# A change to a kernel

A Trainium2 kernel in raw Bass. Each change is traced through the code before it is run; then its result is given, and at the end why.

## The inputs

The reference program's inputs, by name, type and shape:

~~~text
x: float32 [4, 1024, 512]
ctx_1024: float32 [4, 64, 512]
fside_Bx16xSxS2_0: float32 [4, 16, 1024, 64]
L0_xattn_wq: float32 [512, 1024]
L0_xattn_bq: float32 [1024]
L0_xattn_wk: float32 [512, 1024]
L0_xattn_bk: float32 [1024]
L0_xattn_wv: float32 [512, 1024]
L0_xattn_bv: float32 [1024]
L0_xattn_wo: float32 [1024, 512]
L0_xattn_bo: float32 [512]
L0_xattn_ln_g: float32 [512]
L0_xattn_ln_b: float32 [512]
L1_xattn_ln1_g: float32 [512]
L1_xattn_ln1_b: float32 [512]
L1_xattn_ln2_g: float32 [512]
L1_xattn_ln2_b: float32 [512]
L1_xattn_ln3_g: float32 [512]
L1_xattn_ln3_b: float32 [512]
L1_xattn_a1_wq: float32 [512, 512]
L1_xattn_a1_wk: float32 [512, 512]
L1_xattn_a1_wv: float32 [512, 512]
L1_xattn_a1_wo: float32 [512, 512]
L1_xattn_a1_bo: float32 [512]
L1_xattn_a2_wq: float32 [512, 512]
L1_xattn_a2_wk: float32 [512, 512]
L1_xattn_a2_wv: float32 [512, 512]
L1_xattn_a2_wo: float32 [512, 512]
L1_xattn_a2_bo: float32 [512]
L1_xattn_ff_w1: float32 [512, 4096]
L1_xattn_ff_b1: float32 [4096]
L1_xattn_ff_w2: float32 [2048, 512]
L1_xattn_ff_b2: float32 [512]
L1_xattn_d_q1: float32 [1]
L1_xattn_d_k1: float32 [1]
L1_xattn_d_v1: float32 [1]
L1_xattn_d_w1: float32 [1]
L1_xattn_d_q2: float32 [1]
L1_xattn_d_k2: float32 [1]
L1_xattn_d_v2: float32 [1]
L1_xattn_d_w2: float32 [1]
~~~

## The kernel

This version passes the check below. Parts that the changes do not touch are left out, as marked.

~~~python
from contextlib import ExitStack
import concourse.bass as bass
from concourse import mybir
F32 = mybir.dt.float32
F32R = mybir.dt.float32r
BF16 = mybir.dt.bfloat16
FP16 = mybir.dt.float16
ALU = mybir.AluOpType
ACT = mybir.ActivationFunctionType
AX = mybir.AxisListType.X
P = 128
B, S, D = 4, 1024, 512
# ... lines 13 to 22 left out
FT = FF // P
# ... lines 24 to 32 left out
LARGEST = 3.0e38
# ... lines 34 to 97 left out
def block_order():
    order, slot = [], {}
    for b in range(B):
        first = [(NC * b + c, name) for c in range(NC) for name in ("M0", "N0", "M1", "N1", "q1", "k1", "v1")]
        later = [(NC * b + c, name) for c in range(NC) for name in ("o1", "q2", "o2")]
# ... lines 103 to 114 left out
KEPT = {"q1": 0, "k1": 1, "v1": 2, "o1": 3, "q2": 4, "o2": 5}
PREP = ["o1", "q2", "o2"]
PREP_IN = {0: "o1", 1: "q2"}
PREP_SLOTS = range(12, 20, 2)
# ... lines 119 to 124 left out
def bank_fills():
# ... lines 126 to 132 left out
    for b in range(B):
# ... lines 134 to 142 left out
        for n in range(NC * b, NC * b + NC):
            fills += [("s1", n, u, 2 * ((u + n) % 2)) for u in range(UNITS)]
# ... lines 145 to 151 left out
            fills += [("o2", n, t, (4, 5, 2, 3)[t]) for t in range(NT)]
# ... lines 153 to 170 left out
GROUP_DMAS = {"M": 1, "N": 4}
STAGED = 4
class Signal:
    def __init__(self, sem, keys, by=1):
        self.sem = sem
        self.value = {key: by * (n + 1) for n, key in enumerate(keys)}
    def at(self, key):
        return self.value[key]
def build(nc, a, out):
    ctx = ExitStack()
    with ctx:
        def sb(name, shape, dt=F32):
            return ctx.enter_context(nc.sbuf_tensor(name, shape, dt))
        def sem(name):
            return ctx.enter_context(nc.semaphore(name))
        def signal(name, keys, by=1):
            return Signal(sem(name), keys, by)
        def scope(items):
            with ExitStack() as s:
                return [s.enter_context(nc.sbuf_tensor(n, sh, dt)) for n, sh, dt in items]
        def dram(name, shape, dt=F32):
            return nc.dram_tensor(name, shape, dt, kind="Internal").ap()
        kept = dram("kept", (6, 2, P, 2048))
        mixed = dram("mixed", (16, P, 2048))
        pieces = dram("pieces", (PIECES, 2, P, 1024))
        crows = dram("crows", (B, P, H * SC))
        k2s = dram("k2s", (P, HG, B * SC), BF16)
        v2s = dram("v2s", (B * SC, D), BF16)
        rows = {n: sb(f"row_{n}", [P, a[n].shape[0]]) for n in
                ("L0_xattn_bo", "L0_xattn_ln_g", "L0_xattn_ln_b", "L1_xattn_a1_bo", "L1_xattn_a2_bo", "L1_xattn_ff_b2")}
        cols = {n: sb(f"col_{n}", [P, a[n].shape[0] // P]) for n in
                ("L0_xattn_bq", "L0_xattn_bk", "L0_xattn_bv", "L1_xattn_ln1_g", "L1_xattn_ln1_b", "L1_xattn_ln2_g",
                 "L1_xattn_ln2_b", "L1_xattn_ln3_g", "L1_xattn_ln3_b", "L1_xattn_ff_b1")}
        deltas = ("L1_xattn_d_q1", "L1_xattn_d_k1", "L1_xattn_d_v1", "L1_xattn_d_w1",
                  "L1_xattn_d_q2", "L1_xattn_d_k2", "L1_xattn_d_v2", "L1_xattn_d_w2")
        delta = sb("delta", [P, 8])
        inv = sb("inv", [P, 8])
        scale = sb("scale", [P, 2])
        nscale = sb("nscale", [P, 2])
        unit_v = sb("unit_v", [P, 2])
        bk8 = sb("bk8", [P, PAIRS])
        rounder = sb("rounder", [P, 1])
        ident = sb("ident", [P, P])
        ident16 = sb("ident16", [P, P], FP16)
        stats = sb("stats", [P, NT, 6])
        mv = sb("mv", [P, NT, 2])
        ve = sb("ve", [P, NT])
        rstd = sb("rstd", [P, NT])
        mhalf = sb("mhalf", [P, NT])
# ... lines 220 to 226 stand in the diff
        rec1 = sb("rec1", [P, 8])
        k2 = sb("k2", [P, HG, 4 * SC], BF16)
        v2 = sb("v2", [P, PAIRS, 2 * DH], BF16)
        (k2q, v2q) = scope([("k2q", [P, HG, B * SC], BF16), ("v2q", [P, 2, D], BF16)])
        (bq_hi, bq_lo, raw0, raw1, raw2, ps_hi0, ps_hi1, ps_lo0, ps_lo1, ctx_sb, ctxT_hi, ctxT_lo, k0_hi, k0_lo, v0_hi, v0_lo,
         wq_hi, wq_lo, st0, st1, st2, st3, crow_all) = scope(
            [(f"bq_{part}", [P, PAIRS, P], F32R) for part in ("hi", "lo")] + [(f"raw{i}", [P, 4, 512], F32) for i in range(N_RAW)]
            + [(f"ps_hi{i}", [P, 4, 512], F32R) for i in range(2)] + [(f"ps_lo{i}", [P, 4, 512], F32R) for i in range(2)]
            + [("ctx_sb", [P, 2, D], F32), ("ctxT_hi", [P, KT, B * SC], F32R), ("ctxT_lo", [P, KT, B * SC], F32R)]
            + [(f"{n}0_{part}", [P, PAIRS, B * SC], F32R) for n in "kv" for part in ("hi", "lo")]
            + [(f"wq_{part}", [P, PAIRS, D], F32R) for part in ("hi", "lo")]
            + [(f"st{i}", [P, 4, 512], F32) for i in range(STAGED)] + [("crow_all", [P, B, H * SC], F32)])
        raw, ps_hi, ps_lo = [raw0, raw1, raw2], [ps_hi0, ps_hi1], [ps_lo0, ps_lo1]
        st, pq = [st0, st1, st2, st3], [ctx_sb[:, i, :] for i in range(2)]
        x = sb("x", [P, 3 * NT, D])
        q1, k1 = [sb("q1_even", [P, HG, CH], BF16)], [sb("k1_even", [P, HG, CH], BF16)]
        fourth = scope([("fw_hi3", [P, 1024], F32R), ("fw_lo3", [P, 1024], F32R)])
        q1.append(sb("q1_odd", [P, HG, CH], BF16))
        k1.append(sb("k1_odd", [P, HG, CH], BF16))
        v1 = sb("v1", [P, KEYT, D], BF16)
        ht_hi = sb("ht_hi", [P, KT, CH], F32R)
        ht_lo = sb("ht_lo", [P, KT, CH], F32R)
        h3_hi = sb("h3_hi", [P, KT, CH], F32R)
        h3_lo = sb("h3_lo", [P, KT, CH], F32R)
        w0_hi = sb("w0_hi", [P, 4, 512], F32R)
        (mixed0,) = scope([("mixed0", [P, 4, 512], F32)])
        w0_lo = sb("w0_lo", [P, 4, 512], F32R)
        (prep_raw, prep_hi, prep_lo) = scope([("prep_raw", [P, 4, 512], F32), ("prep_hi", [P, 4, 512], F32R),
                                              ("prep_lo", [P, 4, 512], F32R)])
        u_hi = sb("u_hi", [P, 4, CH], F32R)
        u_lo = sb("u_lo", [P, 4, CH], F32R)
        gate = sb("gate", [P, 4, CH])
        w2_hi, w2_lo = scope([("w2_hi", [P, 4, 512], F32R), ("w2_lo", [P, 4, 512], F32R)])
        (_, mixed2) = scope([("pad_mixed2", [P, 4, 512], F32), ("mixed2", [P, 4, 512], F32)])
        fw_hi, fw_lo = [], []
        unsplit = scope([(f"unsplit{i}", [P, 1024], F32) for i in range(2 * F_RING)])[1::2]
        for i in range(F_RING):
            fw_hi.append(sb(f"fw_hi{i}", [P, 1024], F32R))
            fw_lo.append(sb(f"fw_lo{i}", [P, 1024], F32R))
        fw_hi.append(fourth[0])
        fw_lo.append(fourth[1])
        (_, w1_hi, w1_lo) = scope([("pad_w1", [P, 28 * 256], F32), ("w1_hi", [P, 4, 512], F32R), ("w1_lo", [P, 4, 512], F32R)])
        (_, mixed1) = scope([("pad_mixed1", [P, 36 * 256], F32), ("mixed1", [P, 4, 512], F32)])
        (z,) = scope([("z", [P, NT, D], F32)])
        bufs = scope([(f"e0_{i}", [P, 8, SC], F32) for i in range(4)]
                     + [("p0_hi0", [P, CH], F32R), ("p0_hi1", [P, CH], F32R), ("p0_lo0", [P, CH], F32R), ("p0_lo1", [P, CH], F32R)]
                     + [(f"fbias{i}", [P, 8, SC], F32) for i in range(3)] + [("crow", [P, H * SC], F32)])
        e0, p0_hi, p0_lo, fbias, crow = bufs[0:4], bufs[4:6], bufs[6:8], bufs[8:11], bufs[11]
        (_, qt0, qt1) = scope([("pad_qt", [P, NT, D], F32), ("qt0", [P, CH], F32), ("qt1", [P, CH], F32)])
        qt = [qt0, qt1]
        NE, NH = 5, 3
        bufs = scope([(f"e1_{i}", [P, S], F32) for i in range(NE)] + [(f"w1b_{i}", [P, S], FP16) for i in range(NH)]
                     + [(f"w1T_{i}", [P, KEYT, P], BF16) for i in range(8)] + [("q1_turned", [P, HG, CH], BF16)])
        e1, w1b, w1T, q1_turned = bufs[:NE], bufs[NE:NE + NH], bufs[NE + NH:-1], bufs[-1]
# ... lines 281 to 285 left out
        psum = ctx.enter_context(nc.psum_tensor("psum", [P, 8, 512], F32))
# ... lines 287 to 291 left out
        emptied = [sem(f"emptied{i}") for i in range(8)]
# ... lines 293 to 297 left out
        bq_ready = sem("bq_ready")
        shifted = signal("shifted", [("k0", q) for q in range(4)] + [("v0", q) for q in range(4)])
        ctxT_hi_done = signal("ctxT_hi_done", range(2))
        wq_hi_done = signal("wq_hi_done", range(PAIRS))
        group_stored = [sem(f"group_stored{i}") for i in range(STAGED)]
        mixed_blocks = [key for key in BLOCKS if split_on_chip(key)]
        block_hi_done = signal("block_hi_done", [(*key, k) for key in mixed_blocks for k in range(4)])
        block_lo_done = signal("block_lo_done", [(*key, k) for key in mixed_blocks for k in range(4)])
        small_stored = signal("small_stored", ["crow", "k2s", "v2s"], 16)
        kv2_rounded = signal("kv2_rounded", [("k2", 0), ("k2", 1), ("v2", 0), ("v2", 1)])
        prep_loaded = signal("prep_loaded", PREP, 16)
        prep_hi_done = signal("prep_hi_done", PREP)
        prep_lo_done = signal("prep_lo_done", PREP)
        prep_kept = sem("prep_kept")
        raw_piece_loaded = [signal(f"raw_piece_loaded{i}", [v for v in range(PIECES) if PIECE_SLOT[0, v] == i], 16)
                            for i in range(F_RING)]
        piece_hi_done = signal("piece_hi_done", range(PIECES))
        piece_lo_done = signal("piece_lo_done", range(PIECES))
        piece_kept = [signal(f"piece_kept{i}", [v for v in range(PIECES) if PIECE_SLOT[0, v] == i], 32) for i in range(F_RING)]
        x_loaded = [signal(f"x_loaded{i}", [n for n in chunks if n % 3 == i], 16) for i in range(3)]
        out_stored = [signal(f"out_stored{i}", [n for n in chunks if n % 3 == i], 16) for i in range(3)]
        w_loaded = [sem(f"w_loaded{i}") for i in range(3)]
        f_loaded = [sem(f"f_loaded{i}") for i in range(F_RING + 1)]
        fbias_loaded = [sem(f"fbias_loaded{i}") for i in range(3)]
        batch_loaded = signal("batch_loaded", range(B), 7 * 16)
        q1_turned_loaded = signal("q1_turned_loaded", range(CHUNKS), 32)
        p0_used = signal("p0_used", [(n, i) for n in chunks for i in range(NT)])
        w1T_used = signal("w1T_used", [(n, g) for n in chunks for g in range(UNITS // 4) if g % 4 < 3])
        xhi_done = signal("xhi_done", [(n, k) for n in chunks for k in range(KT)])
        fbias_ready = signal("fbias_ready", [(n, i) for n in chunks for i in range(STEPS0)])
        s0_ready = signal("s0_ready", [(n, i) for n in chunks for i in range(STEPS0)])
        e0_done = signal("e0_done", [(n, i) for n in chunks for i in range(STEPS0)])
        sum0_ready = signal("sum0_ready", [(n, i) for n in chunks for i in range(STEPS0)])
        p0_ready = signal("p0_ready", [(n, i) for n in chunks for i in range(STEPS0)])
        phi_done = signal("phi_done", [(n, i) for n in chunks for i in range(STEPS0)])
        batches = [range(NC * b, NC * b + NC) for b in range(B)]
        norms = [(j, n, t) for ns in batches for part in ((0, 1), (2, 3)) for n in ns
                 for js in ((part,) if part[0] == 0 else ((2,), (3,))) for t in range(NT) for j in js]
        var_ready = signal("var_ready", norms)
        rstd_ready = signal("rstd_ready", norms)
        z_keys = [(j, n, t) for ns in batches for part in ((1,), (2, 3)) for n in ns for j in part for t in range(NT)]
        z_ready = signal("z_ready", z_keys)
        bias_added = signal("bias_added", [key for ns in batches for part in (("bo",), ("a1_bo", "a2_bo", "ff_b2"))
                                           for n in ns for key in [(row, n) for row in part]])
        hi_done = signal("hi_done", [key for ns in batches for keys in (
            [[("h1T", n, k) for k in range(KT)] for n in ns],
            [[("a1", n, hg) for hg in range(HG)] + [("h2T", n, k) for k in range(KT)]
             + [("a2", n, t) for t in range(NT)] + [("h3T", n, k) for k in range(KT)] for n in ns]) for ks in keys for key in ks])
        rounded = signal("rounded", [key for ns in batches for keys in (
# ... lines 347 to 353 stand in the diff
        e2_done = signal("e2_done", [(n, t) for n in chunks for t in range(NT)])
        sum2_ready = signal("sum2_ready", [(n, t) for n in chunks for t in range(NT)])
        scaled2 = signal("scaled2", [(n, t) for n in chunks for t in range(NT)])
        w2_ready = signal("w2_ready", [(n, t) for n in chunks for t in range(NT)])
        up_steps = [(n, j, i) for n in chunks for j in range(4) for i in range(4)]
        gelu_done = signal("gelu_done", [(n, j) for n in chunks for j in range(4)])
        u_hi_done = signal("u_hi_done", up_steps)
        u_lo_done = signal("u_lo_done", up_steps)
        step = sem("step")
        def bank_of(key):
            return FILL[key][0]
        def bank(i):
            return psum[:, i, :]
        def wait_filled(eng, key):
            i, n = FILL[key]
            eng.wait_ge(filled[i], n + 1)
        def wait_emptied(eng, key):
            i, n = FILL[key]
            eng.wait_ge(emptied[i], n + 1)
        def wait_block(eng, key):
            eng.wait_ge(w_loaded[SLOT[key]], LANDED[key])
        def wait_block_used(eng, key):
            n, name = key
            if name == "N0":
                eng.wait_ge(p0_used.sem, p0_used.at((n, NT - 1)))
            else:
                last = {"M0": ("s0", n, NT - 1), "M1": ("s0", n, STEPS0 - 1), "N1": ("o0", n, NT - 1)}
                wait_filled(eng, last.get(name, (name, n, 3)))
        def wait_prep_kept(eng, name):
            eng.wait_ge(prep_kept, 32 * (PREP.index(name) + 1))
        def wait_group_stored(eng, g):
            dmas = sum(GROUP_DMAS[GROUPS[i][0]] for i in range(g % STAGED, g + 1, STAGED))
            eng.wait_ge(group_stored[g % STAGED], 16 * dmas)
        def wait_piece(eng, n, v):
            if n == 0:
                eng.wait_ge(piece_lo_done.sem, piece_lo_done.at(v))
            else:
                eng.wait_ge(f_loaded[PIECE_SLOT[n, v]], 32 * PIECE_NTH[n, v])
        def wait_piece_kept(eng, v):
            kept_in = piece_kept[PIECE_SLOT[0, v]]
            eng.wait_ge(kept_in.sem, kept_in.at(v))
        def first_in_S(n):
            return NC * A_SLOTS if begins_in_A(n - 1) else 0
        def first_in_M(n):
            return first_in_S(n) + S_SLOTS
        def xs(n, t):
            return x[:, n % 3 * NT + t, :]
        def by_batch(bank_ap):
            return bank_ap.rearrange("p (m b s) -> p b m s", m=2, b=B)
# ... lines 403 to 405 left out
        SOURCE = {"k0a": ("L0_xattn_wk", 0, 0), "k0b": ("L0_xattn_wk", 0, 512), "v0a": ("L0_xattn_wv", 0, 0),
# ... lines 407 to 410 left out
                  "o2": ("L1_xattn_a2_wo", 0, 0)}
# ... lines 412 to 421 left out
        def _(sp):
# ... lines 423 to 591 left out
            def cross(n):
# ... lines 593 to 615 left out
                if n < NC:
                    keep_prep(PREP_IN[n])
                    if n == 1:
                        load_prep("o2")
# ... lines 620 to 640 left out
            def self_attention(n):
                load_block((n, "o1"))
                for s in range(S_SLOTS):
                    if s == 8 and n % NC == NC - 1 and n + 1 < CHUNKS:
                        load_x(n + 1)
                    if n == 0 and s == PREP_SLOTS[-1] + 2:
                        keep_prep("o2")
# ... lines 648 to 650 left out
            def middle(n):
# ... lines 652 to 655 left out
                for s in range(M_SLOTS):
# ... lines 657 to 663 left out
                    if s == 4:
                        load_block((n, "o2"))
# ... lines 666 to 698 left out
        def _(pool):
# ... lines 700 to 710 left out
            def prep_low_part(name, k):
                if k == 0:
                    pool.wait_ge(prep_hi_done.sem, prep_hi_done.at(name))
                ins = pool.tensor_tensor(prep_lo[:, k, :], prep_raw[:, k, :], prep_hi[:, k, :].bitcast(F32), ALU.subtract)
# ... lines 715 to 729 left out
            def add_bias(n, bias):
                xc = x[:, n % 3 * NT:n % 3 * NT + NT, :]
                row = rows[bias][:].rearrange("p (o d) -> p o d", o=1).broadcast_to((P, NT, D))
                pool.tensor_tensor(xc, xc, row, ALU.add).then_inc(bias_added.sem, 1)
            def add_bias_half(n, bias, half):
                xc = x[:, n % 3 * NT + 2 * half:n % 3 * NT + 2 * half + 2, :]
                row = rows[bias][:].rearrange("p (o d) -> p o d", o=1).broadcast_to((P, 2, D))
                ins = pool.tensor_tensor(xc, xc, row, ALU.add)
# ... lines 738 to 745 left out
            def cross(n):
                def host(s):
                    if n >= NC:
                        feed(NC * (n // NC) - 1, FROM_A, A_SLOTS * (n % NC) + s)
                host(0)
                if n == 0:
                    block_low((n, "M0"), range(4))
                if n == 0:
                    pool.wait_ge(batch_loaded.sem, batch_loaded.at(0))
                    for i in range(3):
                        add_crow(0, i)
                for i in range(STEPS0 + 2):
                    m = i - 2
                    if m >= 0:
                        pool.wait_ge(sum0_ready.sem, sum0_ready.at((n, m)))
                        pool.sem_inc(waits_over, 1)
                        e = e0[m % 4][:]
                        r = rr[m % 2][:, 0:8].rearrange("p (g o) -> p g o", o=1).broadcast_to((P, 8, SC))
                        pool.tensor_tensor(e, e, r, ALU.mult).then_inc(p0_ready.sem, 1)
                    if i < 2:
                        block_low((n, "N0"), range(2 * i, 2 * i + 2))
                    if i in (2, 3):
                        block_low((n, "M1"), range(2 * (i - 2), 2 * (i - 2) + 2))
                    if i == 4:
                        wait_filled(pool, ("xT", n, KT - 1))
                        add_bias_half(n, "L0_xattn_bo", 0)
                    if i in (5, 6):
                        block_low((n, "N1"), range(2 * (i - 5), 2 * (i - 5) + 2))
                    if i == 7:
                        add_bias_half(n, "L0_xattn_bo", 1)
                    if 3 <= i + 1 < STEPS0:
                        add_crow(n, i + 1)
                    host(1 + i)
                host(A_TAIL - 1)
                for t in range(NT):
                    rsqrt(0, n, t)
                    rsqrt(1, n, t)
                    if n == 0:
                        block_low((0, "q1"), range(t, t + 1))
                    host(A_TAIL + t)
                host(A_TAIL + NT)
                host(A_TAIL + NT + 1)
                if n == 0:
                    block_low((0, "k1"), range(4))
                    block_low((0, "v1"), range(4))
                if n < NC:
                    prep_low(PREP_IN[n])
                if n % NC < NC - 1:
                    block_low((n + 1, "M0"), range(4))
                    for i in range(3):
                        add_crow(n + 1, i)
# ... lines 797 to 803 stand in the diff
                    pool.wait_ge(rec_ready.sem, rec_ready.at((n, u // 2)))
                if u >= NH:
                    wait_filled(pool, ("p1T", n, u - NH))
                pool.sem_inc(waits_over, 1)
                pool.tensor_scalar(w1b[u % NH][:], e1[u % NE][:], rec1[:, u % 8:u % 8 + 1], HALF,
                                   ALU.mult, ALU.add).then_inc(w1_ready.sem, 1)
            def piece_low(v):
                r = PIECE_SLOT[0, v]
                pool.wait_ge(piece_hi_done.sem, piece_hi_done.at(v))
                pool.tensor_tensor(fw_lo[r][:], unsplit[r][:], fw_hi[r][:].bitcast(F32), ALU.subtract
                                   ).then_inc(piece_lo_done.sem, 1)
            def feed(n, plan, i):
                if n == 0:
                    for v in pieces_due(plan, LAG_LOW, i):
                        piece_low(v)
                for k in steps_due(plan, LAG_LOW, i):
                    kind, j, m = F_STEPS[k]
                    if kind == "a":
                        pool.wait_ge(u_hi_done.sem, u_hi_done.at((n, j, m)))
                        pool.tensor_tensor(u_lo[:, m, :], gate[:, m, :], u_hi[:, m, :].bitcast(F32), ALU.subtract
                                           ).then_inc(u_lo_done.sem, 1)
            def self_attention(n):
                for s in range(S_SLOTS):
                    u = s - 2
                    if u == 8:
                        pool.wait_ge(z_ready.sem, z_ready.at((1, n, NT - 1)))
                        add_bias(n, "L1_xattn_a1_bo")
                    if 0 <= u < UNITS:
                        scale_unit(n, u)
                    if n == 0 and s in PREP_SLOTS:
                        prep_low_part("o2", PREP_SLOTS.index(s))
                    if n >= 1:
                        feed(n - 1, host_plan(n - 1), first_in_S(n) + s)
            def middle(n):
                def host(s):
                    if n >= 1:
                        feed(n - 1, host_plan(n - 1), first_in_M(n) + s)
                for s in range(2 * NT + 2):
                    host(s)
                    if n == 0 and s == NT + 2:
                        for v in range(F_RING):
                            piece_low(v)
                    if s < NT:
                        rsqrt(2, n, s)
                    if s == NT:
                        pool.wait_ge(z_ready.sem, z_ready.at((2, n, NT - 1)))
                        add_bias(n, "L1_xattn_a2_bo")
                for s in range(2 * NT + 1):
                    host(2 * NT + 2 + s)
                    t = s - 1
                    if 0 <= t < NT:
# ... lines 855 to 858 left out
                        pool.tensor_tensor(e, e, r, ALU.mult).then_inc(scaled2.sem, 1)
# ... lines 860 to 863 left out
                        pool.tensor_scalar(w2b[t % 2][:], e.rearrange("p h s -> p (h s)"), 1.0, HALF, ALU.mult, ALU.add
# ... lines 865 to 886 left out
        def _(act):
# ... lines 888 to 893 left out
            def shift_pairs(kind, q, hi, bias, factor):
                key = (kind, q)
                wait_filled(act, key)
                for m in (2 * q, 2 * q + 1):
                    part = bank(bank_of(key))[:, 256 * (m % 2):256 * (m % 2) + 256]
                    act.activation(hi[:, m, :], part, ACT.Identity, bias=bias[:, m:m + 1], scale=factor)
                    ins = act.activation(part, part, ACT.Identity, bias=bias[:, m:m + 1], scale=factor)
                ins.then_inc(shifted.sem, 1)
            def copy_rows_M(half, j):
# ... lines 903 to 905 left out
                for q in range(2):
                    key = ("M", half, j, q, 0)
                    wait_filled(act, key)
                    act.activation(of_head(st[g % STAGED][:], q, 0), by_batch(bank(bank_of(key))), ACT.Copy
                                   ).then_inc(emptied[bank_of(key)], 1)
            def copy_rows_N(m):
                g = GROUPS.index(("N", m))
                wait_group_stored(act, g - STAGED)
                for pair in range(2):
                    key = ("N", m, pair, 0)
                    wait_filled(act, key)
                    act.activation(st[g % STAGED][:, pair, :], bank(bank_of(key)), ACT.Copy).then_inc(emptied[bank_of(key)], 1)
            rounds = [0]
            def round_up(key, buf, inv_delta, before):
# ... lines 920 to 923 left out
                act.activation(buf, bank(i), ACT.Identity, bias=rounder[:], scale=inv_delta).then_inc(emptied[i], 1)
# ... lines 925 to 938 left out
            for i in range(8):
                key = ("crow", i // 2, i % 2)
                wait_filled(act, key)
                act.activation(of_head(crow_all[:], i // 2, i % 2), by_batch(bank(bank_of(key))), ACT.Copy, scale=0.5
                               ).then_inc(emptied[bank_of(key)], 1)
# ... lines 944 to 962 left out
            def prep_high(name):
                p = PREP.index(name)
                act.wait_ge(prep_loaded.sem, prep_loaded.at(name))
                if p > 0:
                    wait_prep_kept(act, PREP[p - 1])
                act.activation(prep_hi[:], prep_raw[:], ACT.Copy).then_inc(prep_hi_done.sem, 1)
# ... lines 969 to 979 left out
            def norm_T(kind, n, g, bias, hi):
                for k in range(KT):
                    affine((kind, n, k), hi[:, k, :], scale=cols[g][:, k:k + 1], bias=cols[bias][:, k:k + 1])
# ... lines 983 to 990 left out
            def feed(n, plan, i):
# ... lines 992 to 1001 left out
                for k in steps_due(plan, 1, i):
                    kind, j, m = F_STEPS[k]
                    if kind == "g":
# ... lines 1005 to 1008 left out
                        act.activation(gate[:, m, :], bank(bank_of(key)), ACT.Identity,
                                       bias=cols["L1_xattn_ff_b1"][:, FT + 4 * j + m:FT + 4 * j + m + 1]
                                       ).then_inc(emptied[bank_of(key)], 1)
                        if m == 3:
                            wait_emptied(act, ("f", n, k - 1))
                            wait_emptied(act, key)
                            act.activation(gate[:], gate[:], ACT.Gelu).then_inc(gelu_done.sem, 1)
            def cross(n):
                def host(s):
                    if n >= NC:
                        feed(NC * (n // NC) - 1, FROM_A, A_SLOTS * (n % NC) + s)
                host(0)
                for k in range(KT):
                    wait_filled(act, ("xT", n, k))
                    act.activation(ht_hi[:, k, :], bank(bank_of(("xT", n, k))), ACT.Copy).then_inc(xhi_done.sem, 1)
                if n == 0:
                    block_high((n, "M0"))
                block_high((n, "N0"))
                for i in range(STEPS0 + 2):
                    if i == 1:
                        block_high((n, "M1"))
                    if i == 5:
                        block_high((n, "N1"))
                    if i < STEPS0:
                        act.wait_ge(s0_ready.sem, s0_ready.at((n, i)))
                        act.activation(e0[i % 4][:], e0[i % 4][:], ACT.Exp).then_inc(e0_done.sem, 1)
                    m = i - 2
                    if m >= 0:
                        wait_filled(act, ("p0T", n, m))
                        if 0 <= m - 2 < NT:
                            act.wait_ge(p0_used.sem, p0_used.at((n, m - 2)))
                        elif m - 2 >= NT:
                            wait_filled(act, ("o0", n, m - 2 - NT))
                        act.activation(p0_hi[m % 2][:], bank(1), ACT.Copy).then_inc(phi_done.sem, 1)
                    host(1 + i)
                if n == 0:
                    for key in FIRST:
                        block_high(key)
                if n < NC:
                    prep_high(PREP_IN[n])
                for s in range(A_TAIL - 1, A_TAIL + NT):
                    host(s)
                norm_T("h1T", n, "L1_xattn_ln1_g", "L1_xattn_ln1_b", ht_hi)
                host(A_TAIL + NT)
                host(A_TAIL + NT + 1)
                for i, kind in enumerate(("q1", "k1", "v1")):
                    for m in range(4):
                        quantise((kind, n, m), inv[:, i:i + 1])
                        if kind == "v1" and n % NC < NC - 1:
                            block_high((n + 1, "M0"), m, m)
# ... lines 1059 to 1073 stand in the diff
                    if n >= 1:
                        feed(n - 1, host_plan(n - 1), first_in_S(n) + s)
                weighted_high(n, HG - 1)
            def weighted_high(n, hg):
                affine(("a1", n, hg), ht_hi[:, hg, :], scale=unit_v[:, 0:1])
            def middle(n):
                def host(s):
                    if n >= 1:
                        feed(n - 1, host_plan(n - 1), first_in_M(n) + s)
                for s in range(NT + 2):
                    host(s)
                    if n == 0 and s == NT + 1:
                        for v in range(F_RING):
                            piece_high(v)
                for m in range(HG):
                    host(NT + 2 + m)
                    if m == 0:
                        norm_T("h2T", n, "L1_xattn_ln2_g", "L1_xattn_ln2_b", ht_hi)
                    quantise(("q2", n, m), inv[:, 4:5])
                for s in range(NT + 4):
                    host(2 * NT + 2 + s)
                    if s < NT:
                        wait_emptied(act, ("s2", n, s))
                        act.activation(e2[s][:], e2[s][:], ACT.Exp, scale=scale[:, 1:2]).then_inc(e2_done.sem, 1)
                    t = s - 4
                    if t >= 0:
                        affine(("a2", n, t), ht_hi[:, :, t * P:t * P + P], lambda v: v.rearrange("p (m q) -> p m q", q=P),
                               scale=unit_v[:, 1:2])
                for s in range(3 * NT + 6, M_SLOTS + 2):
                    host(s)
                if n % NC == NC - 1 and n + 1 < CHUNKS:
                    block_high((n + 1, "M0"))
                if n >= 1:
                    wait_filled(act, ("f", n - 1, F_AT["a", 3, 3]))
                norm_T("h3T", n, "L1_xattn_ln3_g", "L1_xattn_ln3_b", h3_hi)
            for b in range(B):
                for n in range(NC * b, NC * b + NC):
                    cross(n)
                for n in range(NC * b, NC * b + NC):
                    self_attention(n)
                    middle(n)
            for k in range(NF + 2):
                feed(CHUNKS - 1, ALONE, k)
        @block.vector
        def _(dve):
            steps = [0]
            def link(ins):
                steps[0] += 1
                ins.then_inc(step, 1)
                return ins
# ... lines 1124 to 1133 left out
            dve.tensor_scalar(bk8[:], cols["L0_xattn_bk"][:], DK0 ** -0.5, None, ALU.mult).then_inc(bk_ready, 1)
            dve.wait_ge(ident_ready, 3)
            dve.tensor_copy(ident16[:], ident[:])
            def emptied_bank(ins, key):
                return ins.then_inc(emptied[bank_of(key)], 1)
# ... lines 1139 to 1144 left out
            def low_pairs(kind, q, hi, lo):
# ... lines 1146 to 1148 left out
                emptied_bank(lo_part(lo[:, pair, :], bank(bank_of(key)).rearrange("p (m t) -> p m t", m=2), hi[:, pair, :]), key)
            def copy_rows_M(half, j):
# ... lines 1151 to 1153 left out
                for q in range(2):
                    key = ("M", half, j, q, 1)
                    wait_filled(dve, key)
                    emptied_bank(dve.tensor_copy(of_head(st[g % STAGED][:], q, 1), by_batch(bank(bank_of(key)))), key)
            def copy_rows_N(m):
                g = GROUPS.index(("N", m))
                wait_group_stored(dve, g - STAGED)
                for pair in range(2):
                    key = ("N", m, pair, 1)
                    wait_filled(dve, key)
                    emptied_bank(dve.tensor_copy(st[g % STAGED][:, 2 + pair, :], bank(bank_of(key))), key)
# ... lines 1165 to 1169 left out
            for i in range(2):
# ... lines 1171 to 1173 left out
                emptied_bank(lo_part(ctxT_lo[:, ks, :], bank(bank_of(key)).rearrange("p (k t) -> p k t", k=2), ctxT_hi[:, ks, :]), key)
            for q in range(4):
                low_pairs("k0", q, k0_hi, k0_lo)
            for m in range(PAIRS):
                dve.wait_ge(wq_hi_done.sem, wq_hi_done.at(m))
                emptied_bank(lo_part(wq_lo[:, m, :], bank(bank_of(("wqT", m))), wq_hi[:, m, :]), ("wqT", m))
# ... lines 1180 to 1187 left out
            for i in range(2):
                dq, dk, dv, dw = (delta[:, 4 * i + j:4 * i + j + 1] for j in range(4))
                link(dve.scalar_tensor_tensor(scale[:, i:i + 1], dq, DH ** -0.5, dk, ALU.mult, ALU.mult))
                dve.tensor_tensor(unit_v[:, i:i + 1], dw, dv, ALU.mult)
            landed()
            dve.tensor_scalar(nscale[:], scale[:], -1.0, None, ALU.mult).then_inc(consts_ready, 1)
# ... lines 1194 to 1216 left out
            def residual(key, xt):
                wait_filled(dve, key)
                return emptied_bank(dve.tensor_tensor(xt, bank(bank_of(key)), xt, ALU.add), key)
# ... lines 1220 to 1229 left out
            def normalise(j, n, t):
                dve.wait_ge(rstd_ready.sem, rstd_ready.at((j, n, t)))
                dve.tensor_scalar(z[:, t, :], xs(n, t), mv[:, t, 0:1], rstd[:, t:t + 1],
                                  ALU.subtract, ALU.mult).then_inc(z_ready.sem, 1)
            def low_T(kind, n, hi, lo):
                for k in range(KT):
                    key = (kind, n, k)
                    dve.wait_ge(hi_done.sem, hi_done.at(key))
                    emptied_bank(lo_part(lo[:, k, :], bank(bank_of(key)), hi[:, k, :]), key)
            def feed(n, plan, i):
                for k in steps_due(plan, 1, i):
                    kind, j, m = F_STEPS[k]
                    key = ("f", n, k)
                    if kind == "a":
                        dve.wait_ge(gelu_done.sem, gelu_done.at((n, j)))
                        wait_filled(dve, key)
                        emptied_bank(dve.scalar_tensor_tensor(gate[:, m, :], bank(bank_of(key)),
                                                              cols["L1_xattn_ff_b1"][:, 4 * j + m:4 * j + m + 1],
                                                              gate[:, m, :], ALU.add, ALU.mult), key)
# ... lines 1249 to 1252 left out
            def cross(n):
# ... lines 1254 to 1257 left out
                for k in range(KT):
                    key = ("xT", n, k)
                    dve.wait_ge(xhi_done.sem, xhi_done.at((n, k)))
                    emptied_bank(lo_part(ht_lo[:, k, :], bank(bank_of(key)), ht_hi[:, k, :]), key)
                for i in range(STEPS0 + 2):
                    if i < STEPS0:
# ... lines 1264 to 1268 left out
                        emptied_bank(dve.scalar_tensor_tensor(e.rearrange("p h s -> p (h s)"),
                                                              fbias[number % 3][:].rearrange("p h s -> p (h s)"), 2.0,
                                                              bank(0), ALU.mult, ALU.add), key)
# ... lines 1272 to 1275 left out
                        dve.tensor_tensor(e, e, top, ALU.subtract).then_inc(s0_ready.sem, 1)
                    m = i - 1
                    if 0 <= m < STEPS0:
                        dve.wait_ge(e0_done.sem, e0_done.at((n, m)))
                        if m >= 2:
                            dve.wait_ge(p0_ready.sem, p0_ready.at((n, m - 2)))
                        link(dve.tensor_reduce(rs[m % 2][:, 0:8], e0[m % 4][:], AX, ALU.add))
                        landed()
                        dve.reciprocal(rr[m % 2][:, 0:8], rs[m % 2][:, 0:8]).then_inc(sum0_ready.sem, 1)
                    m = i - 2
                    if m >= 0:
                        dve.wait_ge(phi_done.sem, phi_done.at((n, m)))
                        emptied_bank(lo_part(p0_lo[m % 2][:], bank(1), p0_hi[m % 2][:]), ("p0T", n, m))
                    host(1 + i)
                host(A_TAIL - 1)
                dve.wait_ge(bias_added.sem, bias_added.at(("bo", n)))
                for t in range(NT):
                    host(A_TAIL + t)
                    residual_variance("o0", 0, n, t, EPS0)
                    if t >= 1:
                        normalise(1, n, t - 1)
                    xt = xs(n, t)
                    dve.wait_ge(rstd_ready.sem, rstd_ready.at((0, n, t)))
                    link(dve.scalar_tensor_tensor(xt, xt, mv[:, t, 0:1], rows["L0_xattn_ln_g"][:], ALU.subtract, ALU.mult))
                    landed()
                    link(dve.scalar_tensor_tensor(xt, xt, rstd[:, t:t + 1], rows["L0_xattn_ln_b"][:], ALU.mult, ALU.add))
                    landed()
                    variance(1, n, t, EPS1)
                normalise(1, n, NT - 1)
                low_T("h1T", n, ht_hi, ht_lo)
                host(A_TAIL + NT)
                host(A_TAIL + NT + 1)
                if n % NC == NC - 1 and n > NC:
                    wait_filled(dve, ("f", NC * (n // NC) - 1, PIECE_END[6]))
                for m in range(HG):
                    quantise(("q1", n, m), q1[n % NC][:, m, :])
                for m in range(HG):
                    if n % NC == 0:
                        quantise(("k1", n, m), k1[n % NC][:, m, :])
                    else:
                        quantise_turned(("k1", n, m), k1[n % NC][:, m, :])
                for t in range(NT):
                    quantise(("v1", n, t), v1[:, n % NC * NT + t, :])
            def weighted_low(n, hg):
                key = ("a1", n, hg)
                dve.wait_ge(hi_done.sem, hi_done.at(key))
                emptied_bank(lo_part(ht_lo[:, hg, :], bank(bank_of(key)), ht_hi[:, hg, :]), key)
            def self_attention(n):
                for s in range(S_SLOTS):
# ... lines 1325 to 1333 stand in the diff
                        wait_filled(dve, key)
                        if u % 4 == 0 and u >= 8:
                            g = u // 4 - 2
                            if g % 4 == 3:
                                wait_filled(dve, ("a1", n, g // 4))
                            else:
                                dve.wait_ge(w1T_used.sem, w1T_used.at((n, g)))
                        emptied_bank(dve.tensor_scalar(w1T[u % 8][:].rearrange("p k q -> p (k q)"),
                                                       bank(bank_of(key)).bitcast(FP16), -HALF, W_HIGH, ALU.add, ALU.min), key)
                    hg, at = divmod(s - LAG_T - 19, 16)
                    if hg >= 0 and at == 0:
                        weighted_low(n, hg)
                    if n >= 1:
                        feed(n - 1, host_plan(n - 1), first_in_S(n) + s)
                weighted_low(n, HG - 1)
            def middle(n):
                def host(s):
                    if n >= 1:
                        feed(n - 1, host_plan(n - 1), first_in_M(n) + s)
                dve.wait_ge(bias_added.sem, bias_added.at(("a1_bo", n)))
                for s in range(NT + 2):
                    host(s)
                    if s < NT:
                        residual_variance("o1", 2, n, s, EPS1)
                    if 1 <= s <= NT:
                        normalise(2, n, s - 1)
                for m in range(HG):
                    host(NT + 2 + m)
                    if m == 0:
                        low_T("h2T", n, ht_hi, ht_lo)
                    quantise(("q2", n, m), q2T[:, m, :])
                for s in range(2 * NT + 1):
                    host(2 * NT + 2 + s)
                    if s < NT:
                        key = ("s2", n, s)
                        i = bank_of(key)
                        wait_filled(dve, key)
                        sc = psum[:, i:i + 2, :].rearrange("p i (h s) -> p (i h) s", s=SC)
                        link(dve.tensor_reduce(mx[s % 2][:], sc, AX, ALU.max))
                        landed()
                        top = mx[s % 2][:].rearrange("p (h o) -> p h o", o=1).broadcast_to((P, H, SC))
                        emptied_bank(dve.tensor_tensor(e2[s][:], sc, top, ALU.subtract), key)
                    t = s - 1
                    if 0 <= t < NT:
                        dve.wait_ge(e2_done.sem, e2_done.at((n, t)))
                        link(dve.tensor_reduce(rs[t][:], e2[t][:], AX, ALU.add))
                        landed()
                        link(dve.tensor_scalar(rs[t][:], rs[t][:], delta[:, 7:8], None, ALU.mult))
                        landed()
                        dve.reciprocal(rr[t][:], rs[t][:]).then_inc(sum2_ready.sem, 1)
                    t = s - 3
                    if 0 <= t < NT:
                        key = ("p2T", n, t)
                        wait_filled(dve, key)
                        emptied_bank(dve.tensor_scalar(w2T[t % 2][:].rearrange("p k q -> p (k q)"),
                                                       bank(bank_of(key)).bitcast(FP16), -HALF, W_HIGH, ALU.add, ALU.min), key)
                    t = s - 4
                    if 0 <= t < NT:
# ... lines 1392 to 1394 left out
                        emptied_bank(lo_part(ht_lo[:, :, q], bank(bank_of(key)).rearrange("p (m q) -> p m q", q=P), ht_hi[:, :, q]), key)
                    t = s - 5
                    if 0 <= t < NT:
                        if t == 0:
                            dve.wait_ge(bias_added.sem, bias_added.at(("a2_bo", n)))
                        residual_variance("o2", 3, n, t, EPS1)
# ... lines 1401 to 1416 left out
        def _(pe):
            pe.wait_ge(ident_ready, 3)
            def wait_empty(key):
                i, n = FILL[key]
                if n > 0:
                    pe.wait_ge(emptied[i], n)
            def wait_bank(i, key):
                n = sum(1 for k in FILL if FILL[k][0] == i and ORDER[k] < ORDER[key])
                pe.wait_ge(emptied[i], n)
# ... lines 1426 to 1663 left out
            def self_attention(n):
# ... lines 1665 to 1667 left out
                for s in range(S_SLOTS):
                    if s < UNITS:
                        hg, t, h = s // 16, s // 4 % 4, s % 4
                        wait_empty(("s1", n, s))
                        i = bank_of(("s1", n, s))
                        if s < 2:
                            wait_bank(i + 1, ("s1", n, s))
# ... lines 1675 to 1679 left out
                        done(ins, ("s1", n, s))
# ... lines 1681 to 1683 left out
                    if 0 <= u < UNITS:
                        key = ("p1T", n, u)
                        pe.wait_ge(w1_ready.sem, w1_ready.at((n, u)))
# ... lines 1687 to 1709 left out
            def middle(n):
# ... lines 1711 to 1713 left out
                wait_emptied(pe, ("s1", n, UNITS - 2))
                wait_emptied(pe, ("s1", n, UNITS - 1))
# ... lines 1716 to 1733 left out
                for s in range(2 * NT + 1):
                    host(2 * NT + 2 + s)
                    if s < NT:
# ... lines 1737 to 1743 left out
                        for m in range(HG):
                            o = psum[:, bank_of(key) + m // 2, 256 * (m % 2):256 * (m % 2) + 256]
# ... lines 1746 to 1766 left out
                    if t >= 0:
                        key = ("o2", n, t)
                        if t == 0:
                            wait_block(pe, (n, "o2"))
# ... lines 1771 to 1774 left out
                        done(token_major(bank(bank_of(key)), (n, "o2"), t, of_ht_hi, of_ht_lo), key)
# ... lines 1776 to 1807 left out
~~~

## The check

Each version is built for the chip and then run in the instruction-level simulator with its race detector on. The run must end, and the outputs must be finite and agree with the reference within bounds. A version can fail by a data race, a semaphore race, a deadlock, NaN or inf, wrong values, a read of memory that it has not written, or a refusal by the build. The simulator fills memory that was never written with NaN and refuses most reads of bytes that still belong to an earlier tile.

## Change 1, to the kernel above

~~~diff
--- before.py
+++ after.py
@@ -220,7 +220,7 @@
         mx = [sb(f"row_max{i}", [P, H]) for i in range(2)]
         rs = [sb(f"row_sum{i}", [P, H]) for i in range(NT)]
         rr = [sb(f"row_scale{i}", [P, H]) for i in range(NT)]
-        nb1 = sb("nb1", [P, 4])
+        nb1 = sb("nb1", [P, 8])
         sum1 = sb("sum1", [P, 8])
         den1 = sb("den1", [P, 8])
         mone = sb("mone", [P, 2])
@@ -347,7 +347,7 @@
             [[(kind, n, m) for kind in ("q1", "k1", "v1") for m in range(4)] for n in ns],
             [[("q2", n, m) for m in range(4)] for n in ns]) for ks in keys for key in ks])
         units = [(n, u) for n in chunks for u in range(UNITS)]
-        nb_ready = signal("nb_ready", units)
+        exp1_done = signal("exp1_done", units)
         den_ready = signal("den_ready", [(n, g) for n in chunks for g in range(UNITS // 2)])
         rec_ready = signal("rec_ready", [(n, g) for n in chunks for g in range(UNITS // 2)])
         w1_ready = signal("w1_ready", units)
@@ -797,7 +797,7 @@
             def scale_unit(n, u):
                 if u % 2 == 0:
                     at = slice(u % 8, u % 8 + 2)
-                    wait_emptied(pool, ("s1", n, u + 1))
+                    pool.wait_ge(exp1_done.sem, exp1_done.at((n, u + 1)))
                     pool.tensor_scalar(den1[:, at], sum1[:, at], delta[:, 3:4], None, ALU.mult).then_inc(den_ready.sem, 1)
                     pool.wait_ge(den_ready.sem, den_ready.at((n, u // 2)))
                     pool.tensor_tensor(rec1[:, at], den1[:, at], mone[:], ALU.pow).then_inc(rec_ready.sem, 1)
@@ -1059,15 +1059,9 @@
             def self_attention(n):
                 for s in range(S_SLOTS):
                     if s < UNITS:
-                        act.wait_ge(nb_ready.sem, nb_ready.at((n, s)))
-                        if s >= NE:
-                            act.wait_ge(w1_ready.sem, w1_ready.at((n, s - NE)))
-                        i = bank_of(("s1", n, s))
-                        act.activation(e1[s % NE][:], psum[:, i:i + 2, :].rearrange("p i n -> p (i n)"), ACT.Exp,
-                                       bias=nb1[:, s % 4:s % 4 + 1], scale=-1.0,
-                                       accum_out=sum1[:, s % 8:s % 8 + 1]).then_inc(emptied[i], 1)
-                    if n == 0 and s == PREP_SLOTS[0] - 2:
-                        prep_high("o2")
+                        wait_emptied(act, ("s1", n, s))
+                        act.activation(e1[s % NE][:], e1[s % NE][:], ACT.Exp, bias=nb1[:, s % NE:s % NE + 1], scale=-1.0,
+                                       accum_out=sum1[:, s % 8:s % 8 + 1]).then_inc(exp1_done.sem, 1)
                     hg, at = divmod(s - LAG_T - 18, 16)
                     if hg >= 0 and at == 0:
                         weighted_high(n, hg)
@@ -1325,9 +1319,11 @@
                     if s < UNITS:
                         wait_filled(dve, ("s1", n, s))
                         i = bank_of(("s1", n, s))
-                        scores = psum[:, i:i + 2, :].rearrange("p i n -> p (i n)")
-                        dve.tensor_scalar(scores, scores, nscale[:, 0:1], LARGEST, ALU.mult, ALU.min,
-                                          accum_out=nb1[:, s % 4:s % 4 + 1]).then_inc(nb_ready.sem, 1)
+                        if s >= NE:
+                            dve.wait_ge(w1_ready.sem, w1_ready.at((n, s - NE)))
+                        emptied_bank(dve.tensor_scalar(e1[s % NE][:], psum[:, i:i + 2, :].rearrange("p i n -> p (i n)"),
+                                                       nscale[:, 0:1], LARGEST, ALU.mult, ALU.min,
+                                                       accum_out=nb1[:, s % NE:s % NE + 1]), ("s1", n, s))
                     u = s - LAG_T
                     if 0 <= u < UNITS:
                         key = ("p1T", n, u)
~~~

### Trace

1. The diff, in its order.
 - nb1 goes from [P, 4] to [P, 8], 16 bytes more per partition.
 - The signal `nb_ready` is replaced by `exp1_done`, over the same `units` keys.
 - Pool, `scale_unit`: the wait on emptied for ("s1", n, u + 1) becomes a wait on exp1_done.
 - ACT, `self_attention`: Exp now runs in place on e1[s % NE], waits for emptied, and increments exp1_done. Removed are the waits on nb_ready and w1_ready, the PSUM read, the emptied increment, and the two lines `if n == 0 and s == PREP_SLOTS[0] - 2: prep_high("o2")`.
 - DVE, `self_attention`: tensor_scalar now goes from PSUM to e1[s % NE], accumulates into nb1[:, s % NE], waits on w1_ready from s = 5, and increments emptied.

2. Space and operands. Growth of 16 bytes per partition is small. The DVE op has one PSUM tensor input and an SBUF output, and `nscale[:, 0:1]` is a pointer scalar; the Trainium skill (PSUM) limits VectorE to one PSUM tensor input, which is respected. psum[:, i:i+2, :] is 1024 fp32, matching e1's [P, S]. Column s % 5 lies inside 8. `exp1_done` is defined before its uses, and no printed line still names nb_ready.

3. Is e1 or nb1 written while an older reader is live? Take NE = 5 and n = 0.
 - s = 0: DVE waits filled, writes e1[0] and nb1[:, 0], increments emptied. ACT waits emptied, then reads both and writes e1[0].
 - s = 5: DVE waits w1_ready(0, 0) before writing e1[0] and nb1[:, 0]. Pool gives w1_ready(0, 0) on the op that reads e1[0], after exp1_done(0, 1). ACT's Exp of unit 0 precedes unit 1 and its own increment is counted, so the readers of both slots have finished.
 - s = 63, if UNITS is 64 (hg = s // 16 over four groups): slot 3, wait for unit 58, which also used slot 3.
 The wait on w1_ready(s - NE) orders this reuse.

4. Is sum1 overwritten early? ACT at s = 8 writes sum1 column 0. It waits emptied of unit 8, which DVE gives after w1_ready(0, 3). Pool's den1 for units 0 and 1 completed before rec1, before w1 of unit 0. Ordered. Pool reads sum1[:, 0:2] after exp1_done(0, 1), and ACT increments it after both accumulations.

5. Who empties the s1 banks? Banks are 2 * ((u + n) % 2) and the next. DVE alone reads them now and gives emptied once per unit, as ACT did; counts in FILL are unchanged. ACT no longer touches the s1 banks, so PE's later waits `wait_emptied(pe, ("s1", n, UNITS - 2))` and `UNITS - 1` still cover every reader. The first units of chunk n + 1 carry no w1_ready wait. DVE got through every p1T of chunk n, since `wait_filled(dve, key)` for p1T runs for all units, and PE fills p1T only after w1_ready. So e1 of chunk n is finished by then.

6. Does DVE's new wait on w1_ready close a cycle? At s, unit s - 5 must be scaled; its pair needs exp1_done up to at most unit s - 4, whose DVE op has been issued. Pool also needs p1T of unit s - 8 filled, which needs its bank emptied by DVE at an older unit plus LAG_T. LAG_T and the p1T bank plan are in lines left out, so this stays open; nothing printed shows a cycle.

7. The removed ACT lines. What went with `prep_high("o2")`? Its body waits prep_loaded for "o2", waits prep_kept of "q2", copies prep_raw into prep_hi, and does `.then_inc(prep_hi_done.sem, 1)`. Is another call printed? ACT `cross` has `if n < NC: prep_high(PREP_IN[n])`, and PREP_IN = {0: "o1", 1: "q2"}: two calls, neither for "o2". ACT's `self_attention` is now printed whole, with no call; `middle` is printed whole, with none either. A second hidden call would have made four increments in the version that passes, for three keys, so none is indicated.

8. Who waits on it? Signal values: prep_hi_done is built over PREP = ["o1", "q2", "o2"], so at("o2") = 3. After the two calls in cross(0) and cross(1) the semaphore holds 2. Pool, `self_attention(0)`: `if n == 0 and s in PREP_SLOTS: prep_low_part("o2", PREP_SLOTS.index(s))`. PREP_SLOTS is 12, 14, 16, 18. At s = 12, k = 0, `pool.wait_ge(prep_hi_done.sem, prep_hi_done.at("o2"))` waits for 3.

9. Could anything later on ACT supply the third increment? prep_hi_done is printed with no other producer, so Pool stays at 3 against 2. Following on: Pool did scale_unit for u = 10 at s = 12 before the wait, so the last w1_ready is unit 10. DVE at s = 16 waits w1_ready(0, 11) and stops. ACT then lacks emptied of unit 16 and stops; PE at p1T of unit 11 lacks w1_ready and stops. SP's `keep_prep("o2")` depends on the same data. No engine can move on.

10. Does a fault come before that? Steps 3 to 5 cover the first 12 slots of chunk 0 without an unordered access: e1 there shares bytes with z, but PE's s1 products follow its transposes of z through h1T, q1 and k1, and DVE waits s1 filled before writing. No stale prep_hi is read, since Pool stops before its subtract.

11. Weighing. The score path holds together as far as it is printed. The missing third increment of prep_hi_done is met on every schedule, early in self_attention(0), at Pool's slot 12. The forecast is a hang: Pool waiting for 3 where 2 is the final value, with DVE, ACT and PE stopping behind it.

Verdict before the run: it deadlocks (chance of passing: 3 in 100).

### Result

The version deadlocked.

~~~text
DeadlockException: Deadlock detected!
simulate(): machine quiescent with 21 timeline(s) still parked — deadlock:
  Core 0: PL is stuck at I-1631 (TensorTensor, kernel.py:714): prep_hi_done (Sem144) is 2 and mu
~~~

## Trying a fix

Steps 7 to 9 found this fault: the message leaves prep_hi_done at 2 with Pool's TensorTensor at kernel.py:714 waiting (its text is cut after "mu"), where at("o2") is 3. The repair restores the deleted ACT call of prep_high("o2") at its old slot, ahead of Pool's slot 12.

~~~diff
--- before.py
+++ after.py
@@ -1063,4 +1063,6 @@
                         act.activation(e1[s % NE][:], e1[s % NE][:], ACT.Exp, bias=nb1[:, s % NE:s % NE + 1], scale=-1.0,
                                        accum_out=sum1[:, s % 8:s % 8 + 1]).then_inc(exp1_done.sem, 1)
+                    if n == 0 and s == PREP_SLOTS[0] - 2:
+                        prep_high("o2")
                     hg, at = divmod(s - LAG_T - 18, 16)
                     if hg >= 0 and at == 0:
~~~

ACT issues prep_high("o2") at s = 10, so prep_hi_done reaches 3 before Pool needs it at slot 12. Its waits, prep_loaded and prep_kept of "q2", are those of the passing version. The new score path keeps its reuse of e1, nb1 and sum1 ordered. What remains is the unprinted LAG_T and p1T bank plan, the place of e1 over other scoped buffers, and rounding or a race that the early deadlock hid. Chance of passing: 80 in 100.

The patched version passed the check.

The pass confirms that restoring the call ends the deadlock, and that the new score path shows no race or wrong value in the simulator; the patched version was not run on a chip. The patch cures the fault, because it puts back both the missing increment and the copy into `prep_hi`. It gives up no part of the score-path change, and the printed code shows no other place to mend.

## Why change 1 failed

The deciding rule comes from the code: a wait for a count that the program's increments cannot reach never passes. Before the change, the call hosted in ACT's `self_attention` protected Pool's low part of the "o2" block, by giving the signal its third increment, the one for "o2", once the copy into `prep_hi` was complete.

A chip would hang too, since the missing increment is in the program itself; the Trainium skill's page on debugging hangs lists an unsatisfiable set of semaphore waits as a usual cause. That is not run.

The trace in hindsight. The forecast of a hang was right. Steps 7 and 8 decided it, and both hold. Step 9's stopping point for DVE, slot 16, depends on `LAG_T`, which is left out; with a small lag DVE would park earlier on a p1T bank, and the message as printed names only Pool. Step 10's sharing of bytes between e1 and z follows from the printed successive `scope` calls, which begin at the same place; how many e1 slots overlap z depends on `NT`, which is left out. Step 6 left open whether DVE's new wait on `w1_ready` closes a cycle: the patched version passed with that wait in place, so in the simulator it does not. The same pass supports steps 3 to 5 there.

To carry over. When a rewrite of a loop body deletes an unrelated call hosted in that loop, list the increments inside the deleted call and compare the count that remains with every wait on that semaphore.
